# A change to a kernel

A Trainium2 kernel in raw Bass. Each change is traced through the code before it is run; then its result is given, and at the end why.

## The inputs

The reference program's inputs, by name, type and shape:

~~~text
x: float32 [8, 112, 256]
ctx_1024: float32 [8, 375, 256]
g_xattn: float32 [2]
g_ffn: float32 [2]
L0_xattn_Wq: float32 [256, 256]
L0_xattn_Wkv: float32 [256, 512]
L0_xattn_Wp: float32 [256, 256]
L0_xattn_bp: float32 [256]
L0_xattn_ln_g: float32 [16]
L0_xattn_ln_b: float32 [16]
L0_ffn_weight: float32 [256, 256]
L0_ffn_aux_weight1: float32 [256, 256]
L0_ffn_aux_weight2: float32 [256, 256]
L0_ffn_bias: float32 [256]
L1_xattn_Wq1: float32 [256, 512]
L1_xattn_Wk1: float32 [256, 512]
L1_xattn_Wv1: float32 [256, 512]
L1_xattn_Wk2: float32 [256, 512]
L1_xattn_Wv2: float32 [256, 512]
L1_xattn_Wo: float32 [512, 256]
L1_xattn_bo: float32 [256]
L1_ffn_gate_w: float32 [8, 256]
L1_ffn_gate_up_proj: float32 [8, 2048, 256]
L1_ffn_down_proj: float32 [8, 256, 1024]
~~~

## The kernel

This version passes the check below. Parts that the changes do not touch are left out, as marked.

~~~python
import itertools
import numpy as np
import concourse.bass as bass
from concourse import mybir
from contextlib import ExitStack
F = mybir.dt.float32
FR = mybir.dt.float32r
I32 = mybir.dt.int32
U32 = mybir.dt.uint32
ALU = mybir.AluOpType
ACT = mybir.ActivationFunctionType
AX = mybir.AxisListType
NB, NQ, NC, D = 8, 112, 375, 256
H0, H1 = 16, 8
NT = NB * NQ
# ... lines 16 to 21 stand in the diff
    def put(self, stage, *i):
        self.total[stage] = self.total.get(stage, 0) + 1
        self.ordinal[(stage, *i)] = self.total[stage]
        self.entries.append((stage, *i))
# ... lines 26 to 29 left out
        self.eng, self.met = eng, [{}]
    def wait_ge(self, sem, value):
        if self.met[-1].get(sem.name, 0) < value:
            self.eng.wait_ge(sem, value)
            self.met[-1][sem.name] = value
# ... lines 35 to 43 left out
NQUAD = NB * H0 // 4
# ... lines 45 to 48 left out
    if stage in ("wo", "f2"):
        return "res", i[0] % NB, 2 if stage == "f2" else 1 if i[0] < NB else 3
    if stage in ("kp", "v"):
# ... lines 52 to 90 left out
def attention_order():
    order, timed = Order(), []
    TQ, TP, TL = 5.5, 6.4, 4.4
    T1 = TQ * NQUAD + 4
    def at(time, *entry):
# ... lines 96 to 104 left out
    for k, stage in enumerate(("ff0", "ff0c", "ff1", "ff1c", "ff2", "ff2c")):
        at((9.5, 11.7, 16.5, 19.7, 21.5, 24.7)[k], stage)
    for q in range(NQUAD):
        for d, stage in QUAD:
# ... lines 109 to 115 left out
        for d, stage in PAIR_LAST if last else PAIR:
# ... lines 117 to 126 left out
def expert_order():
    order = Order()
    put = order.put
# ... lines 130 to 139 left out
    for i in range(len(units) + 2):
        if i < len(units):
            x, dc = units[i]
            put("up", x, dc)
            if dc == 2 and x + 1 < NE:
                put("xin", x + 1)
                if x + 2 < NE:
                    put("pair", x + 2)
        if 1 <= i <= len(units):
            put("hid", *units[i - 1])
        if i >= 2:
# ... lines 151 to 157 stand in the diff
                    for c in range(3):
                        put("load", p + 3, c)
        if i < len(units) and dc >= 1 and x + 1 < NE:
            put("split", x + 1, 2 * dc - 2)
            put("split", x + 1, 2 * dc - 1)
    put("far")
    return order
def build(nc, A, out):
    ctx = ExitStack()
    with ctx:
        def sb(name, shape, dt=F):
            return ctx.enter_context(nc.sbuf_tensor(name, shape, dt))
        sems = {}
        def s(name):
            if name not in sems:
                sems[name] = ctx.enter_context(nc.semaphore("s_" + name))
            return sems[name]
        def overlay(size, *groups):
            made = {}
            for group in groups:
                with ExitStack() as own:
                    for name, n, dt in group:
                        made[name] = own.enter_context(nc.sbuf_tensor(name, [128, n], dt))
            sb(groups[0][0][0] + "_all", [128, size])
            return made
# ... lines 183 to 189 stand in the diff
        rstd = sb("rstd", [NQ, NB])
        mhalf = sb("mhalf", [128, 48])
        gt = sb("gt", [128, 4])
        tg = sb("tg", [128, 4])
# ... lines 194 to 201 stand in the diff
                    [("WR0", 6144, F), ("_3", 6144, F), ("WR1", 6144, F), ("_4", 6144, F), ("WR2", 6144, F)],
                    [("WL0", 6144, FR), ("WH0", 6144, FR), ("WL1", 6144, FR), ("WH1", 6144, FR), ("WL2", 6144, FR)])
        S2, HTf = overlay(4096, [("S2", 4096, F)], [("HTf", 4096, FR)]).values()
        def tile(name, *shape):
            a = B[name][0:shape[0], :]
            if len(shape) == 3:
                a = a.rearrange("p (a b) -> p a b", a=shape[1])
# ... lines 209 to 215 stand in the diff
        kraw = tile("kraw", 125, 2, 512)
# ... lines 217 to 225 left out
        XTf, XTo = overlay(1792, [("XT", 1792, F)], [("XTo", 1536, FR)]).values()
        XT = XTf[:, :].rearrange("p (a b) -> p a b", a=2)
# ... lines 228 to 230 left out
        FW = [cols(2048 + 512 * i, 2, 256) for i in range(3)]
# ... lines 232 to 235 left out
        PT = PF[:, 2048:4736].rearrange("p (a b) -> p a b", a=6)
# ... lines 237 to 242 left out
        sv = sb("sv", [125, 2, 32])
        sr = sb("sr", [125, 2, 32])
        rd = sb("rd", [NQ, 16])
        ob, aw, aT = S2[:, 512:960], S2[0:NQ, 1024:1536], S2[:, 1536:1984]
        FT, FC = (S2[:, o:o + 512].rearrange("p (a b) -> p a b", a=2) for o in (2048, 2560))
# ... lines 248 to 254 stand in the diff
        ebase = sb("ebase", [NQ, NE])
# ... lines 256 to 263 stand in the diff
        HT = HTf[:, 0:3072].rearrange("p (j v n) -> p j v n", j=3, v=2)
        HTo = (HTf[:, 3072:4096], XTo[:, 0:1024])
        XGT = XGf[:, :].rearrange("p (j v n) -> p j v n", j=2, v=2)
        XGTo = XTo[:, 1024:1536].rearrange("p (v n) -> p v n", v=2)
# ... lines 268 to 274 stand in the diff
        bank_use, uses, empty = {}, [0, 0, 0], [-1, -1, -1]
        for entry in order.entries:
# ... lines 277 to 305 left out
            w.wait_ge(s("av0"), 4 * (NB - 1 + b))
# ... lines 307 to 313 stand in the diff
            def take(*entry):
# ... lines 315 to 318 left out
            for stage, *i in order.entries:
                if stage == "xt":
                    b, r = i
                    bk = take(stage, b, r)
                    w.wait_ge(s("pool0"), ID_SET)
# ... lines 324 to 374 left out
                elif stage == "S0":
# ... lines 376 to 380 left out
                        for sem_, v in emptied(*(("spk", b, j) for j in range(3)), ("spq", b)):
                            w.wait_ge(sem_, v)
                    for g in range(4):
                        rows = slice(32 * g, 32 * g + 32)
# ... lines 385 to 394 left out
                elif stage == "st":
# ... lines 396 to 399 left out
                    for sem_, v in emptied(("qt2", q)):
                        w.wait_ge(sem_, v)
                    for j, g in itertools.product(range(3), range(4)):
                        rows = slice(32 * g, 32 * g + 32)
# ... lines 404 to 489 left out
                elif stage == "S":
# ... lines 491 to 500 left out
                    for k, (qv, kv) in enumerate(((0, 0), (0, 1), (1, 0))):
                        for z in range(2):
                            rows = slice(64 * z, 64 * z + 64)
# ... lines 504 to 529 left out
                        for sem_, v in emptied(*(("v1", b, j) for j in range(4))):
# ... lines 531 to 596 left out
        def tensor_experts(e, w):
# ... lines 598 to 603 left out
            count = counts(e, w)
            for stage, *i in moe.entries:
                if stage == "xin":
                    x, = i
                    u, j = pair_use[(stage, x)], x % 2
                    bk = PAIRS[u % 3][0]
# ... lines 610 to 616 stand in the diff
                    t.then_inc(s("xin"), 1)
# ... lines 618 to 632 left out
                elif stage == "down":
# ... lines 634 to 637 left out
                    for t_ in range(2):
# ... lines 639 to 645 left out
                        t.then_inc(s("down"), 1)
                elif stage == "over":
                    x, = i
                    with e.If(count[x] > 256):
                        w.met.append(dict(w.met[-1]))
# ... lines 651 to 657 stand in the diff
                elif stage == "far":
                    with e.If(count[NE] > 384):
                        w.met.append(dict(w.met[-1]))
                        for x in range(NE):
                            with e.If(count[x] > 384):
                                w.met.append(dict(w.met[-1]))
                                pairs_out(w, NE - 1)
                                w.wait_ge(s("yc0"), NE)
# ... lines 666 to 672 stand in the diff
                        w.met.pop()
        def counts(e, w):
            w.wait_ge(s("cnt"), 1)
            return [e.value_load(cnt[0:1, x:x + 1], min_val=0, max_val=NT) for x in range(NE + 1)]
# ... lines 677 to 680 left out
        def skipped(e, sem, before, by):
            with e.Else():
                if before:
                    e.wait_ge(sem, before)
                e.sem_inc(sem, by)
        def tensor_tile(e, w, W, k):
            pe, act, dve = s("tile_pe"), s("tile_act"), s("tile_dve")
# ... lines 688 to 730 left out
        def vector_attention(e, w):
            for stage, *i in order.entries:
# ... lines 733 to 746 left out
                elif stage == "stats":
# ... lines 748 to 750 left out
                    e.bn_stats(st[:, b, :], X[:, b, :]).then_inc(s("stats"), 1)
                    w.wait_ge(s("stats"), k - 1)
                    e.bn_aggr(mv[:, b, :], st[:, b, :]).then_inc(s("stats"), 1)
                elif stage == "norm":
                    b, r = i
                    if r == 0:
# ... lines 757 to 763 stand in the diff
                    for sem_, v in emptied(("kp", b, p, 0)):
# ... lines 765 to 767 left out
                    e.tensor_reduce(ss[:, p, :], sq[:, p, :].rearrange("p (h d) -> p h d", d=16), AX.X,
                                    ALU.add).then_inc(s("kss"), 1)
                elif stage == "ksc":
                    b, p = i
                    w.wait_ge(s("sr"), 2 * o_("kss", b, p))
                    w.wait_ge(s("pool0"), KN1_SET)
# ... lines 774 to 840 left out
                elif stage == "res":
                    b, r = i
                    src = ("f2", b) if r == 2 else ("wo", b if r == 1 else NB + b)
# ... lines 844 to 867 left out
        def keys_copy(e, w, b, j):
# ... lines 869 to 872 left out
            dst = KT[b % 2][:, :, j * 125:(j + 1) * 125]
            src = ps[:, bank("spk", b, j), 0:500].rearrange("p (g n) -> p g n", g=4)
# ... lines 875 to 878 left out
            t.then_inc(bank_sem("spk", b, j), 1)
        def pt_copy(e, w, n, f, z):
# ... lines 881 to 887 left out
            dst, src = PT[0:125, 2 * (p % 3) + z, 0:wd], ps[0:125, 2 + z, 0:wd]
# ... lines 889 to 892 left out
        def vector_route(e, w, stage, b):
# ... lines 894 to 899 left out
                e.tensor_reduce(q["mx"], ps[0:NQ, bk, 0:8], AX.X, ALU.max).then_inc(s("rmax"), 1)
                w.wait_ge(s("rmax"), b + 1)
                e.tensor_scalar(r["t"], ps[0:NQ, bk, 0:8], q["mx"], None, ALU.subtract).then_inc(bank_sem("rt0", b), 1)
            elif stage == "rt2":
# ... lines 904 to 909 left out
                w.wait_ge(s("rconst"), 4)
                first_of(e, w, c + 3, r["p"], q["v1"], r["e1"], q["a"], r["o1"])
                w.wait_ge(s("rchain"), c + 7)
                e.scalar_tensor_tensor(r["p2"], r["o1"], -2.0, r["p"], ALU.mult, ALU.add).then_inc(s("rchain"), 1)
            elif stage == "rt3":
                first_of(e, w, c + 8, r["p2"], q["v2"], r["e2"], q["b"], r["o2"])
                w.wait_ge(s("rchain"), c + 12)
                e.tensor_tensor(r["m"], r["o1"], r["o2"], ALU.add).then_inc(s("rchain"), 1)
            elif stage == "rt4":
                e.tensor_tensor(q["s1"], q["v1"], q["v2"], ALU.add).then_inc(s("rchain"), 1)
# ... lines 920 to 927 stand in the diff
                if b == 0:
                    w.wait_ge(s("rconst"), 5)
# ... lines 930 to 932 left out
                e.tensor_tensor(r["u"], ps[0:NQ, bk, 0:8], base_[:, k, :], ALU.add).then_inc(s("rchain"), 1)
                e.tensor_tensor(base_[:, j, :], ps[0:NQ, bk, 8:16], base_[:, k, :],
                                ALU.add).then_inc(bank_sem("rt4", b), 1)
                at = c + 18
# ... lines 937 to 942 left out
                    e.tensor_copy(i_[:, b:b + 1], s_).then_inc(s("rchain"), 1)
# ... lines 944 to 946 left out
            e.tensor_reduce(v, src, AX.X, ALU.max).then_inc(s("rchain"), 1)
            w.wait_ge(s("rchain"), at + 1)
            e.scalar_tensor_tensor(eq, src, v, dec[:, :], ALU.is_equal, ALU.mult).then_inc(s("rchain"), 1)
            w.wait_ge(s("rchain"), at + 2)
            e.tensor_reduce(mx, eq, AX.X, ALU.max).then_inc(s("rchain"), 1)
            w.wait_ge(s("rchain"), at + 3)
            e.tensor_scalar(oh, eq, mx, None, ALU.is_equal).then_inc(s("rchain"), 1)
        def vector_experts(e, w):
# ... lines 955 to 963 left out
            count = counts(e, w)
            for stage, *i in moe.entries:
# ... lines 966 to 969 left out
                elif stage == "xin":
# ... lines 971 to 973 left out
                    e.tensor_tensor(XGT[:, j, 1, :], ps[:, PAIRS[u % 3][0], :], f_(XGT[:, j, 0, :]),
                                    ALU.subtract).then_inc(s(f"pair{u % 3}"), 1)
                elif stage == "up":
# ... lines 977 to 979 left out
                    w.wait_ge(s("silu"), n + 1)
# ... lines 981 to 987 stand in the diff
                elif stage == "down" and i[1] == 3:
                    x, k = i[0], 2 * (i[0] % 2)
# ... lines 990 to 996 stand in the diff
                        w.met.append(dict(w.met[-1]))
                        vector_tile(e, w, x)
                        w.met.pop()
                    skipped(e, s("tile_dve"), 5 * x, 5)
                elif stage == "far":
                    with e.If(count[NE] > 384):
                        w.met.append(dict(w.met[-1]))
                        for x in range(NE):
                            with e.If(count[x] > 384):
                                w.met.append(dict(w.met[-1]))
                                for c in range(6):
                                    cs = slice(c * 1024, (c + 1) * 1024)
                                    w.wait_ge(s("far_wh"), 6 * x + c + 1)
# ... lines 1010 to 1024 stand in the diff
            e.tensor_tensor(XGTo[:, 1, :], ps[:, 5, 0:256], f_(XGTo[:, 0, :]), ALU.subtract).then_inc(dve, 1)
            for q in range(2):
                w.wait_ge(pe, 6 * k + 2 + q)
                w.wait_ge(act, 6 * k + 2 + q)
                e.tensor_tensor(HS[:, q * 512:(q + 1) * 512], SG[:, q, :], ps[:, 2 * q + 1, :], ALU.mult).then_inc(dve, 1)
            for q, bk in ((0, 4), (1, 7)):
                o = slice(q * 512, (q + 1) * 512)
                w.wait_ge(act, 6 * k + 4 + q)
                e.tensor_tensor(HTo[1][:, o], ps[:, bk, :], f_(HTo[0][:, o]), ALU.subtract).then_inc(dve, 1)
        def split_low(e, w, x, c):
            cs = slice(c * 1024, (c + 1) * 1024)
            w.wait_ge(s("wh"), 6 * x + c + 1)
            e.tensor_tensor(WL[x % 3][:, cs], WR[x % 3][:, cs], f_(WH[x % 2][:, cs]),
# ... lines 1038 to 1054 stand in the diff
            e.dma_start(G, A["lng16"].partition_broadcast(NQ)).then_inc(s("in_g"), 16)
            e.dma_start(Bt, A["lnb16"].partition_broadcast(NQ)).then_inc(s("in_bt"), 16)
# ... lines 1057 to 1060 left out
            e.activation(tg[:, :], gt[:, :], ACT.Tanh).then_inc(s("act0"), 1)
        def scalar_attention(e, w):
            for stage, *i in order.entries:
                if stage == "xtc":
                    b, r = i
                    w.wait_ge(s("xt"), o_("xt", b, r))
# ... lines 1067 to 1072 stand in the diff
                    w.wait_ge(s("dve0"), PS_SET)
# ... lines 1074 to 1077 left out
                    e.activation(kraw[:, p, :], ps[0:125, bank("kp", b, p, 0), :], ACT.Copy).then_inc(bank_sem("kp", b, p, 0), 1)
                elif stage == "vc":
                    b, p = i
                    w.wait_ge(s("v"), o_("vc", b, p))
                    w.wait_ge(s("pool0"), V0_SET)
# ... lines 1083 to 1095 left out
                    e.activation(QA[b % 2], ps[:, bank("spq", b), 0:448], ACT.Copy).then_inc(bank_sem("spq", b), 1)
# ... lines 1097 to 1103 left out
                                 ACT.Copy).then_inc(bank_sem("qt2", q), 1)
# ... lines 1105 to 1111 left out
                elif stage in ("ff0c", "ff1c", "ff2c"):
                    src = stage[:3]
                    dst = {"ff0": FT, "ff1": FC, "ff2": FW[0]}[src]
# ... lines 1115 to 1118 left out
                elif stage == "k1c":
# ... lines 1120 to 1126 left out
                    e.activation(KK[buf][:, 2 * f, 0:487], ps[:, bk, 0:487], ACT.Copy).then_inc(s("k1a"), 1)
                elif stage == "q1c":
# ... lines 1129 to 1132 left out
                        w.wait_ge(s("scores"), scores_of(n - 2))
# ... lines 1134 to 1140 stand in the diff
                    b, j = i
                    n, rows = NB + b, NQ if j == 0 else 125
                    w.wait_ge(s("v1"), o_("v1", b, j))
# ... lines 1144 to 1147 left out
                    e.activation(VV[b % 2][0:rows, j, :], ps[0:rows, bank("v1", b, j), :],
                                 ACT.Copy).then_inc(bank_sem("v1", b, j), 1)
# ... lines 1150 to 1189 left out
        def scalar_experts(e, w):
# ... lines 1191 to 1194 left out
            count = counts(e, w)
            for stage, *i in moe.entries:
# ... lines 1197 to 1214 left out
                elif stage == "hid":
                    n = 4 * i[0] + i[1]
                    w.wait_ge(*pair_done("up", *i))
                    if n >= 3:
                        w.wait_ge(s("down"), 2 * (n - 2))
                    e.activation(HT[:, n % 3, 0, :], H32[:, n % 2, :], ACT.Copy).then_inc(s("hhi"), 1)
                elif stage == "down" and i[1] == 3:
                    x, k = i[0], 2 * (i[0] % 2) + 1
# ... lines 1223 to 1229 stand in the diff
                        w.met.append(dict(w.met[-1]))
# ... lines 1231 to 1237 stand in the diff
                    with e.If(count[NE] > 384):
                        w.met.append(dict(w.met[-1]))
                        for x in range(NE):
                            with e.If(count[x] > 384):
# ... lines 1242 to 1244 left out
                                for c in range(6):
                                    cs = slice(c * 1024, (c + 1) * 1024)
# ... lines 1247 to 1253 stand in the diff
                                e.sem_inc(s("tile_act"), 24)
                                if x:
# ... lines 1256 to 1262 stand in the diff
            for q in range(2):
                w.wait_ge(pe, 6 * k + 2 + q)
                e.activation(SG[:, q, :], ps[:, 2 * q, :], ACT.Silu).then_inc(act, 1)
            for q, bk in ((0, 4), (1, 7)):
# ... lines 1267 to 1273 stand in the diff
            if x >= 2:
                w.wait_ge(s("down"), 8 * (x - 1))
            e.activation(WH[x % 2][:, cs], WR[x % 3][:, cs], ACT.Copy).then_inc(s("wh"), 1)
        def pool_start(e, w):
            e.memset(ident[:, :], 0.0).then_inc(s("pool0"), 1)
            w.wait_ge(s("pool0"), 1)
# ... lines 1280 to 1291 stand in the diff
                if stage == "rs0":
                    bs = slice(1, NB) if i[0] else slice(0, 1)
                    w.wait_ge(s("stats0"), 2 * bs.stop)
                    e.tensor_scalar(ve[:, bs], mv[:, bs, 1], EPS, None, ALU.add).then_inc(s("rstd0"), 1)
                    w.wait_ge(s("rstd0"), 2 * i[0] + 1)
                    e.tensor_tensor(rstd[:, bs], ve[:, bs], mhalf[0:NQ, bs], ALU.pow).then_inc(s("rstd0"), 1)
# ... lines 1298 to 1301 left out
                    e.tensor_scalar(ve[:, b:b + 1], mv[:, b, 1:2], EPS, None, ALU.add).then_inc(s("rstd"), 1)
# ... lines 1303 to 1325 left out
                elif stage == "rconst":
                    e.iota(ebi[:, 0, :], pattern=[[NT, NE]], base=0, channel_multiplier=0).then_inc(s("rconst"), 1)
                    e.iota(ebi[:, 1, :], pattern=[[-1, NE]], base=NE, channel_multiplier=0).then_inc(s("rconst"), 1)
                    w.wait_ge(s("rconst"), 1)
                    e.tensor_copy(ebase[:, :], ebi[:, 0, :]).then_inc(s("rconst"), 1)
                    w.wait_ge(s("rconst"), 2)
                    e.tensor_copy(dec[:, :], ebi[:, 1, :]).then_inc(s("rconst"), 1)
                    w.wait_ge(s("rconst"), 3)
                    e.tensor_copy(base_[:, 0, :], ebase[:, :]).then_inc(s("rconst"), 1)
                    w.wait_ge(s("ksc"), order.total["ksc"])
                    e.memset(ones[:, :], 1.0).then_inc(s("rconst"), 1)
# ... lines 1337 to 1342 stand in the diff
                    for z in range(2):
                        k = 2 * (p % 2) + z
                        e.tensor_scalar(P[:, k, 0:487], P[:, k, 0:487], rinv[:, k:k + 1], None,
                                        ALU.mult).then_inc(s("psc"), 1)
                elif stage == "split" and i[1] % 2:
                    split_low(e, w, *i)
                elif stage == "rt5":
# ... lines 1350 to 1380 stand in the diff
            e.dma_start(Wkv[:, :, :], pk("L0_xattn_Wkv")).then_inc(s("in_Wkv"), 16)
            e.dma_start(X[:, 0:2, :], A["x"][0:2].rearrange("b p d -> p b d")).then_inc(s("in_x0"), 16)
            for what in ("in_Wkv", "in_ct0", "in_Wq"):
                w.wait_ge(s(what), 16)
            e.dma_start(CT[:, :, 375:750], pk("ctxT")[:, :, 375:750]).then_inc(s("in_ct1"), 16)
            e.dma_start(X[:, 2:NB, :], A["x"][2:NB].rearrange("b p d -> p b d")).then_inc(s("in_x"), 16)
            e.dma_start(CT[:, :, 750:3000], pk("ctxT")[:, :, 750:3000]).then_inc(s("in_ct2"), 16)
# ... lines 1388 to 1395 left out
            e.dma_start(GW[:, :, :], pk("gate_wT")).then_inc(s("in_GW"), 16)
# ... lines 1397 to 1406 stand in the diff
                    x, c = i
                    w.wait_ge(s("v1"), order.total["v1"])
# ... lines 1409 to 1411 left out
                    if x == 2:
                        w.wait_ge(s("scores"), scores_of(2 * NB - 1))
                        w.wait_ge(s("wo"), order.total["wo"])
                    if x >= 3:
                        w.wait_ge(s("down"), 8 * (x - 2))
                    src = A["dwnT"][x] if c == 2 else A["gupT"][x, :, c * 2048:(c + 1) * 2048]
                    e.dma_start(WR[x % 3][:, c * 2048:(c + 1) * 2048], src).then_inc(s(f"wg{x % 3}{c}"), 16)
                elif stage == "pair":
                    x, = i
                    w.wait_ge(s("scatter"), 32 * NB)
                    for t_ in range(2):
                        k = 2 * (x % 2) + t_
# ... lines 1424 to 1453 stand in the diff
                        for x in range(NE):
# ... lines 1455 to 1484 stand in the diff
        @block.sync
# ... lines 1486 to 1492 left out
        def _(e):
            w = Engine(e)
# ... lines 1495 to 1501 stand in the diff
            scalar_start(e, w)
# ... lines 1503 to 1538 left out
~~~

## The check

Each version is built for the chip and then run in the instruction-level simulator with its race detector on. The run must end, and the outputs must be finite and agree with the reference within bounds. A version can fail by a data race, a semaphore race, a deadlock, NaN or inf, wrong values, a read of memory that it has not written, or a refusal by the build. The simulator fills memory that was never written with NaN and refuses most reads of bytes that still belong to an earlier tile.

## Change 1, to the kernel above

~~~diff
--- before.py
+++ after.py
@@ -16,6 +16,7 @@
 NE, NI = 8, 1024
 KT1 = [(0, 112), (112, 125), (237, 125), (362, 125)]
 EPS = 1e-5
+ROW = D + 2
 class Order:
     def __init__(self):
         self.entries, self.ordinal, self.total = [], {}, {}
@@ -151,7 +152,9 @@
             p, pdc = units[i - 2]
             put("down", p, pdc)
             if pdc == 3:
+                put("sent", p)
                 put("over", p)
+                put("oversent", p)
                 if p + 1 < NE:
                     put("ahead", p + 1)
                 if p + 3 < NE:
@@ -183,7 +186,7 @@
         ps = ctx.enter_context(nc.psum_tensor("ps", [128, 8, 512], F))
         ident = sb("ident", [128, 128])
         X = sb("X", [NQ, NB, D])
-        XN = sb("XN", [NQ, NB, D])
+        XN = sb("XN", [NQ, NB, ROW])
         st = sb("st", [NQ, NB, 6])
         mv = sb("mv", [NQ, NB, 2])
         ve = sb("ve", [NQ, NB])
@@ -194,8 +197,8 @@
         w1n = ("Wq1", "Wk1", "Wv1", "Wk2", "Wv2")
         B = overlay(30720,
                     [("CT", 6000, F)] + [(n, 1024, F) for n in w1n] +
-                    [("KT0", 1504, F), ("QA0", 448, F), ("QB0", 448, F), ("V00", 1536, F), ("ZT", 1024, F),
-                     ("_0", 2784, F), ("KN0", 2048, F), ("KN1", 2048, F), ("kraw", 1024, F), ("KT1", 1504, F),
+                    [("KT0", 1504, F), ("QA0", 448, F), ("QB0", 448, F), ("V00", 1536, F), ("ZT", 1032, F),
+                     ("_0", 2776, F), ("KN0", 2048, F), ("KN1", 2048, F), ("kraw", 1024, F), ("KT1", 1504, F),
                      ("QA1", 448, F), ("QB1", 448, F), ("V01", 1536, F), ("GB", 512, F), ("_5", 1264, F), ("WO", 1024, F)],
                     [("_1", 11120, F), ("KK0", 3904, FR), ("QL0", 896, FR), ("_6", 896, F), ("VV0", 2048, F), ("_2", 3088, F),
                      ("KK1", 3904, FR), ("QL1", 896, FR), ("_7", 896, F), ("VV1", 2048, F)],
@@ -209,7 +212,7 @@
             if len(shape) == 4:
                 a = a.rearrange("p (a b c) -> p a b c", a=shape[1], b=shape[2])
             return a
-        CT, ZT = tile("CT", 128, 2, 3000), tile("ZT", 128, 1024)
+        CT, ZT = tile("CT", 128, 2, 3000), tile("ZT", 128, 4 * ROW)
         KT = [tile(f"KT{i}", 128, 4, 376) for i in range(2)]
         QA, QB = ([tile(f"{n}{i}", 128, 448) for i in range(2)] for n in ("QA", "QB"))
         KN = [tile(f"KN{i}", 125, 4, 512) for i in range(2)]
@@ -248,7 +251,7 @@
         tt = sb("tt", [NQ, 2, D])
         G, Bt = (B["GB"][0:NQ, i * 256:(i + 1) * 256] for i in range(2))
         R = {n: sb("r_" + n, [NQ, NB, NE]) for n in ("p", "e1", "o1", "e2", "o2", "p2", "m", "t", "u")}
-        r1 = {n: sb("q_" + n, [NQ, NB]) for n in ("mx", "z", "v1", "v2", "a", "b", "w1", "w2", "s1", "s2", "d")}
+        r1 = {n: sb("q_" + n, [NQ, NB]) for n in ("mx", "z", "v1", "v2", "a", "b", "s1", "s2", "d")}
         i1, i2 = sb("i1", [NQ, NB], U32), sb("i2", [NQ, NB], U32)
         cnt = sb("cnt", [NQ, NE + 1], I32)
         dec = sb("dec", [NQ, NE])
@@ -256,8 +259,19 @@
         base_ = sb("base", [NQ, 2, NE])
         ebi = sb("ebi", [NQ, 2, NE], I32)
         tri, ones = sq[0:NQ, 0, 0:NQ], sq[0:NQ, 1, 0:NQ]
-        xs = nc.dram_tensor("xs", [NE * NT, D], F).ap()
-        ys = nc.dram_tensor("ys", [NE * NT, D], F).ap()
+        XN2 = B["_2"][0:NQ, 0:NB * ROW].rearrange("p (a b) -> p a b", a=NB)
+        EX = sb("EX", [128, NE, 3, 2])
+        own, own_i, rows_f, rows_i = (sb(n, [128, NE, 3], d) for n, d in
+                                      (("own", F), ("own_i", I32), ("rows_f", F), ("rows_i", I32)))
+        Y2 = B["WR2"][0:NQ, 0:NB * 512].rearrange("p (b c d) -> p b c d", b=NB, c=2)
+        xs = nc.dram_tensor("xs", [NE * NT, ROW], F).ap()
+        ys = nc.dram_tensor("ys", [2 * NT + NE * 3 * 128 + 1, D], F).ap()
+        def weight(x, t_):
+            return EX[:, x, t_, 0:1]
+        def result_rows(x, t_):
+            return bass.IndirectOffsetOnAxis(ap=rows_i[:, x, t_:t_ + 1], axis=0)
+        def scatter(e, rows, src):
+            return e.indirect_dma_start(ys, rows, src, None)
         PTf = PF[:, 1536:5120]
         HS = PTf[:, 0:1024]
         SG, H32 = (PTf[:, o:o + 1024].rearrange("p (a b) -> p a b", a=2) for o in (1024, 2048))
@@ -268,7 +282,6 @@
         YSo = PTf[:, 3072:3328]
         YS = cols(2048, 4, 256)
         XG = PF[:, 0:1280].rearrange("p (a b) -> p a b", a=5)
-        Y2 = XTf[:, 0:1024].rearrange("p (a b) -> p a b", a=4)
         order, moe = attention_order(), expert_order()
         o_ = order.n
         place = {entry: k for k, entry in enumerate(order.entries)}
@@ -307,7 +320,7 @@
         def split_done(x, c):
             return s("wl_pool" if c % 2 else "wl_dve"), 3 * x + c // 2 + 1
         ONES_SET, PS_SET, ZT_SET, KV_SET, Q_SET, G_SET = 2, 5, 4, 11, 17, 19
-        ID_SET, MH_SET, V0_SET, KN1_SET = 2, 3, 7, 9
+        ID_SET, MH_SET, V0_SET, KN1_SET = 2, 3, 8, 10
         def heads(tile_):
             return tile_.rearrange("p (h d) -> p h d", d=32)
         def tensor_attention(e, w):
@@ -610,7 +623,7 @@
                     if u >= 3:
                         w.wait_ge(s(f"pair{u % 3}"), u // 3)
                     for t_ in range(2):
-                        w.wait_ge(s(f"xg{2 * j + t_}"), 16 * (x // 2 + 1))
+                        w.wait_ge(s(f"xg{2 * j + t_}"), 32 * (x // 2 + 1))
                         for k in range(2):
                             t = e.transpose(ps[:, bk, k * 256 + t_ * 128:k * 256 + t_ * 128 + 128],
                                             XG[:, 2 * j + t_, k * 128:(k + 1) * 128], ident[:, :])
@@ -651,7 +664,7 @@
                         pairs_out(w, x)
                         w.wait_ge(s("yc0"), x + 1)
                         w.wait_ge(s("yc1"), x + 1)
-                        w.wait_ge(s("xg4"), 16 * (x + 1))
+                        w.wait_ge(s("xg4"), 32 * (x + 1))
                         tensor_tile(e, w, (WH[x % 2], WL[x % 3]), x)
                         w.met.pop()
                     skipped(e, s("tile_pe"), 6 * x, 6)
@@ -666,7 +679,7 @@
                                 w.wait_ge(s("yc1"), NE)
                                 w.wait_ge(s("far_wl"), 6 * (x + 1))
                                 for k in range(4):
-                                    w.wait_ge(s("far_x"), 16 * (4 * x + k + 1))
+                                    w.wait_ge(s("far_x"), 32 * (4 * x + k + 1))
                                     tensor_tile(e, w, (WH[0], WL[0]), NE + 4 * x + k)
                                 w.met.pop()
                             skipped(e, s("tile_pe"), 6 * (NE + 4 * x), 24)
@@ -757,7 +770,7 @@
                         w.wait_ge(s("rstd0"), 4 if b else 2)
                     else:
                         w.wait_ge(s("rstd"), 2 * o_("stats", b, r))
-                    e.tensor_scalar(XN[:, b, :], X[:, b, :], mv[:, b, 0:1], rstd[:, b:b + 1], ALU.subtract,
+                    e.tensor_scalar(XN[:, b, 0:D], X[:, b, :], mv[:, b, 0:1], rstd[:, b:b + 1], ALU.subtract,
                                     ALU.mult).then_inc(s("norm"), 1)
                 elif stage == "kss":
                     b, p = i
@@ -920,8 +933,9 @@
                 w.wait_ge(s("rchain"), c + 14)
                 e.reciprocal(q["s2"], q["s1"]).then_inc(s("rchain"), 1)
                 w.wait_ge(s("rchain"), c + 15)
-                e.tensor_tensor(q["w1"], q["v1"], q["s2"], ALU.mult).then_inc(s("rchain"), 1)
-                e.tensor_tensor(q["w2"], q["v2"], q["s2"], ALU.mult).then_inc(s("rchain"), 1)
+                for to, v in ((XN, "v1"), (XN2, "v2")):
+                    e.scalar_tensor_tensor(to[:, b, D:D + 1], q[v], q["s2"], tg[0:NQ, 3:4], ALU.mult,
+                                           ALU.mult).then_inc(s("rchain"), 1)
             else:
                 k, j, bk = b % 2, 1 - b % 2, bank("rt4", b)
                 w.wait_ge(s("rt4"), b + 1)
@@ -981,7 +995,12 @@
                     e.tensor_tensor(H32[:, n % 2, :], SG[:, n % 2, :], ps[:, PAIRS[u % 3][1], :],
                                     ALU.mult).then_inc(s(f"pair{u % 3}"), 1)
                 elif stage == "hid":
-                    n = 4 * i[0] + i[1]
+                    x, n = i[0], 4 * i[0] + i[1]
+                    if i[1] == 1:
+                        for k in (2 * (x % 2), 2 * (x % 2) + 1):
+                            w.wait_ge(s(f"xg{k}"), 32 * (x // 2 + 1))
+                        w.wait_ge(s("xg4"), 32 * (x + 1))
+                        rows_of(e, w, x, slice(0, 3), 2 * x)
                     w.wait_ge(s("hhi"), n + 1)
                     e.tensor_tensor(HT[:, n % 3, 1, :], H32[:, n % 2, :], f_(HT[:, n % 3, 0, :]),
                                     ALU.subtract).then_inc(s("hid"), 1)
@@ -990,7 +1009,7 @@
                     w.wait_ge(s("down"), 2 * (4 * x + 3) + 1)
                     if x >= 2:
                         w.wait_ge(s(f"y{k}"), 16 * (x // 2))
-                    e.tensor_copy(YS[:, k, :], ps[:, 5, 0:256]).then_inc(s("yc0"), 1)
+                    e.tensor_scalar(YS[:, k, :], ps[:, 5, 0:256], weight(x, 0), None, ALU.mult).then_inc(s("yc0"), 1)
                 elif stage == "over":
                     x, = i
                     with e.If(count[x] > 256):
@@ -1010,15 +1029,26 @@
                                     e.tensor_tensor(WL[0][:, cs], WR[0][:, cs], f_(WH[0][:, cs]),
                                                     ALU.subtract).then_inc(s("far_wl"), 1)
                                 for k in range(4):
+                                    w.wait_ge(s("far_x"), 32 * (4 * x + k + 1))
+                                    rows_of(e, w, x, slice(2, 3), 2 * (NE + 4 * x + k))
                                     vector_tile(e, w, NE + 4 * x + k)
                                 w.met.pop()
                             with e.Else():
+                                e.wait_ge(s("rows"), 2 * (NE + 4 * x))
+                                e.sem_inc(s("rows"), 8)
                                 e.wait_ge(s("tile_dve"), 5 * (NE + 4 * x))
                                 e.sem_inc(s("tile_dve"), 20)
                                 if x:
                                     e.wait_ge(s("far_wl"), 6 * x)
                                 e.sem_inc(s("far_wl"), 6)
                         w.met.pop()
+        def rows_of(e, w, x, t, at):
+            given = EX[:, x, t, 1].bitcast(I32)
+            w.wait_ge(s("rconst"), 11)
+            e.scalar_tensor_tensor(rows_f[:, x, t], given, 0.0, own[:, x, t], ALU.is_equal,
+                                   ALU.mult).then_inc(s("rows"), 1)
+            w.wait_ge(s("rows"), at + 1)
+            e.tensor_tensor(rows_i[:, x, t], rows_f[:, x, t], given, ALU.add).then_inc(s("rows"), 1)
         def vector_tile(e, w, k):
             pe, act, dve = s("tile_pe"), s("tile_act"), s("tile_dve")
             w.wait_ge(act, 6 * k + 1)
@@ -1038,17 +1068,10 @@
                             ALU.subtract).then_inc(split_done(x, c)[0], 1)
         def vector_combine(e, w):
             for b in range(NB):
-                s0, s1 = 2 * b % 4, (2 * b + 1) % 4
-                w.wait_ge(s(f"g{s0}"), 16 * (b // 2 + 1))
-                e.tensor_scalar(tt[:, b % 2, :], Y2[0:NQ, s0, :], r1["w1"][:, b:b + 1], None,
-                                ALU.mult).then_inc(s("comb"), 1)
-                w.wait_ge(s("comb"), 3 * b + 1)
-                w.wait_ge(s(f"g{s1}"), 16 * (b // 2 + 1))
-                e.scalar_tensor_tensor(tt[:, b % 2, :], Y2[0:NQ, s1, :], r1["w2"][:, b:b + 1], tt[:, b % 2, :],
-                                       ALU.mult, ALU.add).then_inc(s("comb"), 1)
-                w.wait_ge(s("comb"), 3 * b + 2)
-                e.scalar_tensor_tensor(X[:, b, :], tt[:, b % 2, :], tg[0:NQ, 3:4], X[:, b, :], ALU.mult,
-                                       ALU.add).then_inc(s("comb"), 1)
+                w.wait_ge(s(f"in_y{b}"), 16)
+                for c in range(2):
+                    w.wait_ge(s("comb"), 2 * b + c)
+                    e.tensor_tensor(X[:, b, :], X[:, b, :], Y2[:, b, c, :], ALU.add).then_inc(s("comb"), 1)
         def scalar_start(e, w):
             e.dma_start(CT[:, :, 0:375], A["ctxT"].rearrange("(k p) n -> p k n", p=128)[:, :, 0:375]).then_inc(s("in_ct0"), 16)
             e.dma_start(Wq0[:, :, :], A["L0_xattn_Wq"].rearrange("(k p) n -> p k n", p=128)).then_inc(s("in_Wq"), 16)
@@ -1067,6 +1090,9 @@
                     e.activation(XT[:, :, b * NQ:(b + 1) * NQ],
                                  ps[:, bank("xt", b, r), 0:2 * NQ].rearrange("p (k n) -> p k n", k=2),
                                  ACT.Copy).then_inc(bank_sem("xt", b, r), 1)
+                    if r == 3:
+                        w.wait_ge(s("rconst"), 9)
+                        e.activation(XN2[:, b, 0:D], XN[:, b, 0:D], ACT.Copy).then_inc(s("xn2"), 1)
                 elif stage == "kq":
                     b, p = i
                     w.wait_ge(s("kp"), o_("kq", b, p))
@@ -1134,7 +1160,6 @@
                     else:
                         first_layer_left(w, b)
                         w.wait_ge(s("zero_xs"), 16 * 14)
-                        w.wait_ge(s("zero_ys"), 16 * 14)
                     e.activation(QL[buf][:, 0, :, :], ps[:, bk, 0:448].rearrange("p (f n) -> p f n", f=4), ACT.Copy,
                                  scale=0.125).then_inc(s("q1a"), 1)
                 elif stage == "v1c":
@@ -1223,7 +1248,7 @@
                     w.wait_ge(s("down"), 2 * (4 * x + 3) + 2)
                     if x >= 2:
                         w.wait_ge(s(f"y{k}"), 16 * (x // 2))
-                    e.activation(YS[:, k, :], ps[:, 6, 0:256], ACT.Copy).then_inc(s("yc1"), 1)
+                    e.activation(YS[:, k, :], ps[:, 6, 0:256], ACT.Copy, scale=weight(x, 1)).then_inc(s("yc1"), 1)
                 elif stage == "over":
                     x, = i
                     with e.If(count[x] > 256):
@@ -1231,7 +1256,7 @@
                         pairs_out(w, x)
                         if x:
                             w.wait_ge(s("tile_y"), 16 * x)
-                        scalar_tile(e, w, x)
+                        scalar_tile(e, w, x, x)
                         w.met.pop()
                     skipped(e, s("tile_act"), 6 * x, 6)
                 elif stage == "far":
@@ -1247,7 +1272,7 @@
                                     e.activation(WH[0][:, cs], WR[0][:, cs], ACT.Copy).then_inc(s("far_wh"), 1)
                                 for k in range(4):
                                     w.wait_ge(s("tile_y"), 16 * (NE + 4 * x + k))
-                                    scalar_tile(e, w, NE + 4 * x + k)
+                                    scalar_tile(e, w, NE + 4 * x + k, x)
                                 w.met.pop()
                             with e.Else():
                                 e.wait_ge(s("tile_act"), 6 * (NE + 4 * x))
@@ -1256,7 +1281,7 @@
                                     e.wait_ge(s("far_wh"), 6 * x)
                                 e.sem_inc(s("far_wh"), 6)
                         w.met.pop()
-        def scalar_tile(e, w, k):
+        def scalar_tile(e, w, k, x):
             pe, act = s("tile_pe"), s("tile_act")
             w.wait_ge(pe, 6 * k + 1)
             e.activation(XGTo[:, 0, :], ps[:, 5, 0:256], ACT.Copy).then_inc(act, 1)
@@ -1267,7 +1292,7 @@
                 w.wait_ge(pe, 6 * k + 4 + q)
                 e.activation(HTo[0][:, q * 512:(q + 1) * 512], ps[:, bk, :], ACT.Copy).then_inc(act, 1)
             w.wait_ge(pe, 6 * k + 6)
-            e.activation(YSo, ps[:, 6, 0:256], ACT.Copy).then_inc(act, 1)
+            e.activation(YSo, ps[:, 6, 0:256], ACT.Copy, scale=weight(x, 2)).then_inc(act, 1)
         def split_high(e, w, x, c):
             cs = slice(c * 1024, (c + 1) * 1024)
             w.wait_ge(s(f"wg{x % 3}{c // 2}"), 16 * (x // 3 + 1))
@@ -1280,12 +1305,13 @@
             e.affine_select(out=ident[:, :], in_=ident[:, :], compare_op=ALU.not_equal, fill=1.0, base=0,
                             pattern=[[-1, 128]], channel_multiplier=1).then_inc(s("pool0"), 1)
             e.memset(mhalf[:, :], -0.5).then_inc(s("pool0"), 1)
+            e.memset(YSo, 0.0).then_inc(s("pool0"), 1)
             for k in range(2):
                 e.memset(V0[k], 0.0).then_inc(s("pool0"), 1)
-                w.wait_ge(s("pool0"), 4 + 2 * k)
+                w.wait_ge(s("pool0"), 5 + 2 * k)
                 e.memset(V0[k].rearrange("p b (h d) -> p (b h) d", d=32)[:, :, 16:17], 1.0).then_inc(s("pool0"), 1)
             e.memset(KN[1], 0.0).then_inc(s("pool0"), 1)
-            w.wait_ge(s("pool0"), 8)
+            w.wait_ge(s("pool0"), 9)
             e.memset(KN[1][:, 0:3, :].rearrange("p t (h d) -> p (t h) d", d=32)[:, :, 16:17], 1.0).then_inc(s("pool0"), 1)
         def pool_attention(e, w):
             for stage, *i in order.entries:
@@ -1337,6 +1363,16 @@
                     w.wait_ge(s("rconst"), 6)
                     e.affine_select(out=tri[:, :], in_=ones[:, :], compare_op=ALU.is_ge, fill=0.0, base=-1,
                                     pattern=[[1, NQ]], channel_multiplier=-1).then_inc(s("rconst"), 1)
+                    w.wait_ge(s("qt2"), NQUAD)
+                    w.wait_ge(s("spk"), order.total["spk"])
+                    w.wait_ge(s("spq"), NB)
+                    for k, to in enumerate((XN, XN2)):
+                        e.iota(to[:, :, D + 1:ROW].bitcast(I32), pattern=[[NQ, NB], [0, 1]], base=1 + k * NT,
+                               channel_multiplier=1).then_inc(s("rconst"), 1)
+                    e.iota(own_i[:, :, :], pattern=[[384, NE], [128, 3]], base=1 + 2 * NT,
+                           channel_multiplier=1).then_inc(s("rconst"), 1)
+                    w.wait_ge(s("rconst"), 10)
+                    e.tensor_copy(own[:, :, :], own_i[:, :, :]).then_inc(s("rconst"), 1)
                 elif stage == "sc":
                     p = pair(*i)
                     w.wait_ge(s("rinv"), p + 1)
@@ -1350,31 +1386,43 @@
                     b, = i
                     w.wait_ge(s("norm"), o_("norm", b, 3))
                     w.wait_ge(s("zero_xs"), 16 * 14)
-                    w.wait_ge(s("zero_ys"), 16 * 14)
-                    for z, i_ in enumerate((i1, i2)):
+                    w.wait_ge(s("xn2"), b + 1)
+                    for z, (i_, rows) in enumerate(((i1, XN), (i2, XN2))):
                         w.wait_ge(s("rchain"), 24 * b + 21 + 3 * z)
-                        e.indirect_dma_start(xs, bass.IndirectOffsetOnAxis(ap=i_[:, b:b + 1], axis=0), XN[:, b, :],
+                        e.indirect_dma_start(xs, bass.IndirectOffsetOnAxis(ap=i_[:, b:b + 1], axis=0), rows[:, b, :],
                                              None).then_inc(s("scatter"), 16)
         def pool_experts(e, w):
             for stage, *i in moe.entries:
                 if stage == "split" and i[1] % 2:
                     split_low(e, w, *i)
-        def pool_combine(e, w):
-            for k in range(4):
-                w.wait_ge(s(f"y{k}"), 16 * (NE // 2))
-            w.wait_ge(s("tile_y"), 16 * NE)
-            w.wait_ge(s("cnt"), 1)
-            v = e.value_load(cnt[0:1, NE:NE + 1], min_val=0, max_val=NT)
-            with e.If(v > 384):
-                e.wait_ge(s("far_done"), 1)
-            w.wait_ge(s("rchain"), order.total["rt5"] * 24)
-            for b in range(NB):
-                for c, i_ in enumerate((i1, i2)):
-                    k = (2 * b + c) % 4
-                    if b >= 2:
-                        w.wait_ge(s("comb"), 3 * (b - 2) + 2)
-                    e.indirect_dma_start(Y2[0:NQ, k, :], None, ys,
-                                         bass.IndirectOffsetOnAxis(ap=i_[:, b:b + 1], axis=0)).then_inc(s(f"g{k}"), 16)
+                elif stage == "sent":
+                    x, = i
+                    w.wait_ge(s("rows"), 2 * x + 2)
+                    for t_ in range(2):
+                        k = 2 * (x % 2) + t_
+                        w.wait_ge(s(f"yc{t_}"), x + 1)
+                        scatter(e, result_rows(x, t_), YS[:, k, :]).then_inc(s(f"y{k}"), 16)
+                elif stage == "oversent":
+                    x, = i
+                    w.wait_ge(s("tile_act"), 6 * (x + 1))
+                    scatter(e, result_rows(x, 2), YSo).then_inc(s("tile_y"), 16)
+                elif stage == "far":
+                    count = counts(e, w)
+                    with e.If(count[NE] > 384):
+                        w.met.append(dict(w.met[-1]))
+                        for x in range(NE):
+                            with e.If(count[x] > 384):
+                                w.met.append(dict(w.met[-1]))
+                                for k in range(4):
+                                    n = NE + 4 * x + k
+                                    w.wait_ge(s("rows"), 2 * (n + 1))
+                                    w.wait_ge(s("tile_act"), 6 * (n + 1))
+                                    scatter(e, result_rows(x, 2), YSo).then_inc(s("tile_y"), 16)
+                                w.met.pop()
+                            with e.Else():
+                                e.wait_ge(s("tile_y"), 16 * (NE + 4 * x))
+                                e.sem_inc(s("tile_y"), 64)
+                        w.met.pop()
         def sync_start(e, w):
             def pk(name):
                 return A[name].rearrange("(k p) n -> p k n", p=128)
@@ -1397,10 +1445,9 @@
         def sync_attention(e, w):
             w.wait_ge(s("dve0"), ZT_SET)
             w.wait_ge(s("sc0"), 8)
-            for name, dst in (("zero_xs", xs), ("zero_ys", ys)):
-                dz = dst.rearrange("(p r) d -> p (r d)", p=128)
-                for k in range(14):
-                    e.dma_start(dz[:, k * 1024:(k + 1) * 1024], ZT).then_inc(s(name), 16)
+            dz = xs.rearrange("(p r) d -> p (r d)", p=128)
+            for k in range(14):
+                e.dma_start(dz[:, k * 4 * ROW:(k + 1) * 4 * ROW], ZT).then_inc(s("zero_xs"), 16)
         def sync_experts(e, w):
             for stage, *i in moe.entries:
                 if stage == "load":
@@ -1424,30 +1471,18 @@
                         if x >= 2:
                             w.wait_ge(s("xin"), x - 1)
                         row = x * NT + t_ * 128
-                        e.dma_start(XG[:, k, :], xs[row:row + 128, :]).then_inc(s(f"xg{k}"), 16)
+                        e.dma_start(XG[:, k, :], xs[row:row + 128, 0:D]).then_inc(s(f"xg{k}"), 16)
+                        e.dma_start(EX[:, x, t_, :], xs[row:row + 128, D:ROW]).then_inc(s(f"xg{k}"), 16)
                 elif stage == "ahead":
                     x, = i
                     if x >= 1:
-                        w.wait_ge(s("xg4"), 16 * x)
+                        w.wait_ge(s("xg4"), 32 * x)
+                        w.wait_ge(s("tile_pe"), 6 * (x - 1) + 1)
                     row = x * NT + 256
-                    e.dma_start(XG[:, 4, :], xs[row:row + 128, :]).then_inc(s("xg4"), 16)
-                elif stage == "down" and i[1] == 3:
-                    x, = i[:1]
-                    for t_ in range(2):
-                        k, row = 2 * (x % 2) + t_, x * NT + t_ * 128
-                        w.wait_ge(s(f"yc{t_}"), x + 1)
-                        e.dma_start(ys[row:row + 128, :], YS[:, k, :]).then_inc(s(f"y{k}"), 16)
-                elif stage == "over":
-                    x, = i
-                    if x == 0:
-                        count = counts(e, w)
-                    with e.If(count[x] > 256):
-                        w.met.append(dict(w.met[-1]))
-                        row = x * NT + 256
-                        w.wait_ge(s("tile_act"), 6 * (x + 1))
-                        e.dma_start(ys[row:row + 128, :], YSo).then_inc(s("tile_y"), 16)
-                        w.met.pop()
-                    skipped(e, s("tile_y"), 16 * x, 16)
+                    e.dma_start(XG[:, 4, :], xs[row:row + 128, 0:D]).then_inc(s("xg4"), 16)
+                    e.dma_start(EX[:, x, 2, :], xs[row:row + 128, D:ROW]).then_inc(s("xg4"), 16)
+                elif stage == "over" and i[0] == 0:
+                    count = counts(e, w)
                 elif stage == "far":
                     with e.If(count[NE] > 384):
                         w.met.append(dict(w.met[-1]))
@@ -1455,30 +1490,33 @@
                             with e.If(count[x] > 384):
                                 w.met.append(dict(w.met[-1]))
                                 w.wait_ge(s("down"), 8 * NE)
-                                w.wait_ge(s("xg4"), 16 * NE)
+                                w.wait_ge(s("xg4"), 32 * NE)
                                 for c in range(3):
                                     src = A["dwnT"][x] if c == 2 else A["gupT"][x, :, c * 2048:(c + 1) * 2048]
                                     e.dma_start(WR[0][:, c * 2048:(c + 1) * 2048], src).then_inc(s("far_w"), 16)
                                 for k in range(4):
                                     row, n = x * NT + 384 + 128 * k, NE + 4 * x + k
-                                    e.dma_start(XG[:, 4, :], xs[row:row + 128, :]).then_inc(s("far_x"), 16)
-                                    w.wait_ge(s("tile_act"), 6 * (n + 1))
-                                    e.dma_start(ys[row:row + 128, :], YSo).then_inc(s("tile_y"), 16)
+                                    w.wait_ge(s("tile_y"), 16 * n)
+                                    e.dma_start(XG[:, 4, :], xs[row:row + 128, 0:D]).then_inc(s("far_x"), 16)
+                                    e.dma_start(EX[:, x, 2, :], xs[row:row + 128, D:ROW]).then_inc(s("far_x"), 16)
                                 w.met.pop()
                             with e.Else():
-                                e.wait_ge(s("tile_y"), 16 * (NE + 4 * x))
-                                e.sem_inc(s("tile_y"), 64)
                                 if x:
-                                    e.wait_ge(s("far_x"), 64 * x)
+                                    e.wait_ge(s("far_x"), 128 * x)
                                     e.wait_ge(s("far_w"), 48 * x)
-                                e.sem_inc(s("far_x"), 64)
+                                e.sem_inc(s("far_x"), 128)
                                 e.sem_inc(s("far_w"), 48)
                         w.wait_ge(s("tile_y"), 16 * 5 * NE)
                         w.met.pop()
-                        e.sem_inc(s("far_done"), 1)
         def sync_combine(e, w):
+            for k in range(4):
+                w.wait_ge(s(f"y{k}"), 16 * (NE // 2))
+            w.wait_ge(s("tile_y"), 16 * NE)
             for b in range(NB):
-                w.wait_ge(s("comb"), 3 * (b + 1))
+                src = ys[1:1 + 2 * NT, :].rearrange("(c t) d -> t c d", c=2)[b * NQ:(b + 1) * NQ]
+                e.dma_start(Y2[:, b, :, :], src).then_inc(s(f"in_y{b}"), 16)
+            for b in range(NB):
+                w.wait_ge(s("comb"), 2 * (b + 1))
                 e.dma_start(out[b, :, :], X[:, b, :]).then_inc(s("out"), 16)
             w.wait_ge(s("out"), 16 * NB)
         block = ctx.enter_context(nc.Block())
@@ -1495,7 +1533,6 @@
             pool_start(e, w)
             pool_attention(e, w)
             pool_experts(e, w)
-            pool_combine(e, w)
         @block.scalar
         def _(e):
             w = Engine(e)
~~~

### Trace

1. Hunks in order.
- `ROW = D + 2` = 258. Order entries `sent` and `oversent` are added.
- XN becomes [112, 8, 258]. ZT grows to 1032 and `_0` shrinks to 2776. q_w1 and q_w2 go.
- New: XN2 in `_2`, EX, own, own_i, rows_f, rows_i. Y2 moves to WR2. xs is 258 wide; ys gets 2·NT + 3072 + 1 rows.
- V0_SET and KN1_SET rise by one. xg, xg4 and far_x count 32 per load.
- Routing weights go to column D of XN and XN2, and results are scaled at evacuation.
- `rows_of` and semaphore `rows` are added; `far` gets matching terms.
- Combine becomes two adds, with semaphore comb at 2 per b.
- Scalar copies XN to XN2 (xn2). Pool gains a YSo memset, three iotas, one copy, and all result scatters (y0–3, tile_y).
- Sync loads EX, waits tile_pe in `ahead`, no longer zeroes ys, and reads ys back through in_y0–7.

2. Shapes. xs has 8·896 = 7168 rows, 56 per partition of `dz`; 56·258 = 14448 = 14·1032, so 14 DMAs cover it. ys: tokens use rows 1..1792; own is 1793 + 384x + 128t + p, at most 4864, and the row count is 1792 + 3072 + 1 = 4865. The last row is in bounds.

3. Overlay offsets in floats. Group 1: CT and five weights end at 11120, KT0 12624, QA0 13072, QB0 13520, V00 15056, ZT 16088, `_0` 18864, KN0 20912, KN1 22960. `_0` still ends where it did. Group 2: KK0 ends 15024, QL0 15920, `_6` 16816, VV0 18864, then `_2`. XN2 takes 18864..20928, 2064 of 3088. It therefore lies on all of KN0, 16 floats of KN1, and part of WH1 (18432..24576). ZT still meets QL0, and q1c keeps its `zero_xs` wait.

4. Can XN2 be written while KN0 is in use? Before the iotas Pool waits for all ksc, then `qt2` NQUAD, `spk` total and `spq` NB. Scalar copies only after `rconst` 9. Counting: two early iotas, three copies, ones and affine give 7; the XN and XN2 iotas give 8 and 9; own_i 10; own 11. The wait of 10 before copying own is right. Vector's column-D write follows the router of the second layer, long after the key transposes on TensorE. The place of `rconst` in the order is left out, so whether Pool blocks too early there cannot be read; its needed consumers (rt2, xtc at r = 3) are late.

5. Can WH1 overwrite XN2 under a scatter? The first WH1 write is split(1, 0), issued at i = 1 after hid(0, 0). That needs up(0, 0), xin 0 and pair 0, and pair 0 has `w.wait_ge(s("scatter"), 32 * NB)`. The chain orders it. WR1 ends at 18432 and WR2 starts at 24576, so the loads miss XN2.

6. Scatter contents. rt4 writes weights as rchain increments c+16 and c+17; scatters wait 24b+21 and 24b+24. XN2 features wait `xn2` b+1, increments made in b order. Id columns are 1 + 112b + p, plus 896 for the second choice. The gate is now multiplied once into the weight, `q[v]·s2·tg`, replacing the gate in the old combine.

7. YSo is PF columns 4608..4864; PT ends at 4736 and its copies cover partitions 0:125. The memset fills what PT leaves unwritten. It is the fourth pool0 increment: V0 ones are then 6 and 8, KN1 9 and 10, matching the waits 5, 7, 9 and V0_SET 8, KN1_SET 10. ksc and vc wait for those, so later PT writes follow the memset.

8. EX counts. Pair x adds 16 + 16 to xg{k}; for x = 0, 2, 6 the waits are 32, 64, 128. Pair x+2 waits `xin` x+1, so xin x has already observed the full count; the extra Vector waiter cannot be met by mixed increments. xg4 for x = 0, 1, 7 is 32, 64, 256, with `ahead` waiting 32x first. Scalar reads `weight(x, 1)` after `down`, which follows TensorE's xg wait; `weight(x, 2)` follows its xg4 wait.

9. Is XG[:, 4] protected now that sync's tile_act wait is gone? `ahead` x waits `tile_pe` 6(x−1)+1, which Scalar also uses as the sign that the transposes are done, or the skip's 6x. Could this deadlock with Vector's hid(x, 1) wait on xg4? hid(x, 1) is at i = 4x+2; over(x−1) is at i = 4x+1 on every engine, so it comes first. No cycle appears.

10. Row indices. For x = 0, 1, 7 rows_of waits 2x+1 = 1, 3, 15 and ends at 16 after x = 7. Unused rows have id 0, so `given == 0` times own gives a private dump row; values stay below 2^24, exact in Vector's fp32 arithmetic. Pool waits `rows` 2x+2 before sending. int32 and fp32 inputs are all SBUF.

11. tile_y. Pool scatters even for skipped experts, so 0 and 1 may be in flight together. Can a wait at 16x pass on mixed completions? Before a taken x, only x scatters have been issued, since scatter x needs tile_act 6(x+1) from that very tile. 16x is all of them; the Trainium skill's DMA page warns of mixing only when a further DMA can fill the count. In `far`, sync waits 16n before reloading EX and XG, covering rows_i and YSo too; repeated own rows are serialised by the same wait. Else arms add 64, 8, 128, 48, 24.

12. Could Pool's `sent` stall needed splits? At i = 4p+5 it waits yc and tile_act of expert p, whose weights were split earlier. Vector, Scalar and TensorE reach that point without split p+2. No cycle.

13. Combine. y0–3 at 64 and tile_y at 128 mean every scatter has landed; with `far`, sync also waits 640. Y2 occupies 4096 of WR2's 6144; its last user is expert 5. Loads and destination are both [112, 2, 256], one semaphore each. comb waits 2b, 2b+1, output at 2b+2.

14. The new SBUF is below 1 KiB per partition, and the semaphore growth is a few names. Result scatter offsets are [128, 1] int32, DRAM target whole; activation scale and tensor_scalar pointers for the weights are [128, 1].

15. No fault follows from the printed lines. The riskiest new access is XN2 over KN0 and WH1, closed by the spk/spq/qt2 waits and by `32 * NB` on scatter. The hidden place of `rconst` and hidden uses of whole XN rows leave some doubt. The forecast is a pass.

Verdict before the run: it passes the check (chance of passing: 77 in 100).

### Result

The version failed with a data race.

~~~text
RaceCondition: Single-core race (core 0)
READ(WL1) without proper synchronization with prior op WRITE(WR1) that updates s_wg10 to 48, but this READ only waited on s_wg10 >= 32. The prior op is SDMA packets on HWDGE queue of SP (qSPDynamicHW) engines 0,1,2,3,4,5,6,7,8,9,10,11,12,13,14,15 (#94 on engine 0).
Prior Instruction I-259 :  SP DMACopy wait:S[s_down]>=40 out=[dt.float32@WR1_set:[[6144, 128], [1, 2048]]] in=[dt.float32@in_gupT_set+3670016:[[4096, 128], [1, 2048]]] queue=qSPDynamicHW mode=Copy oob_is_err=True cce_op=AluOpType.bypass single_packet=False ant_dge_precooked=True  update:S[s_wg10]+=16
Current Instruction I-10077 :  PE Matmult out=[dt.float32@ps_set:[[4096, 128], [1, 512]]] in=[dt.float32r@WL1_set:[[6144, 128], [1, 512]], dt.float32r@XTo_set+1024:[[1536, 128], [1, 128]]] start_tensor_calc=False stop_tensor_calc=False tile_size=(128, 128) tile_position=(0, 0) 
~~~

## Trying a fix

The message names SP's load into `WR1`, I-259, which waits only for `s_down` >= 40 and raises `s_wg10` to 48. From `8 * (x - 2)` that is x = 7. `WL1` is the overlay of `WR1`, and the reading Matmult takes `XTo`, so it is the overflow tile of expert 4 in `tensor_tile`, issued after that expert's down matmuls. Before the change, sync's `over` arm waited for `tile_act` 6(x+1) before the later `load`. Moving the scatter to Pool removed that wait; `ahead` supplies only `tile_pe` 6(x-1)+1, the transposes. The load needs `tile_pe` 6(x-2), the end of tile x-3; waiting there leaves Pool's scatters alone. `far` has the same slip: after tile k = 3 nothing holds the next expert's `WR[0]` load. It needs `tile_y` 16(NE+4x) first.

~~~diff
--- before.py
+++ after.py
@@ -1462,4 +1462,5 @@
                     if x >= 3:
                         w.wait_ge(s("down"), 8 * (x - 2))
+                        w.wait_ge(s("tile_pe"), 6 * (x - 2))
                     src = A["dwnT"][x] if c == 2 else A["gupT"][x, :, c * 2048:(c + 1) * 2048]
                     e.dma_start(WR[x % 3][:, c * 2048:(c + 1) * 2048], src).then_inc(s(f"wg{x % 3}{c}"), 16)
@@ -1492,4 +1493,5 @@
                                 w.wait_ge(s("down"), 8 * NE)
                                 w.wait_ge(s("xg4"), 32 * NE)
+                                w.wait_ge(s("tile_y"), 16 * (NE + 4 * x))
                                 for c in range(3):
                                     src = A["dwnT"][x] if c == 2 else A["gupT"][x, :, c * 2048:(c + 1) * 2048]
~~~

For x = 3, 4, 7 the new count is 6, 12, 30, reached when tile 0, 1 or 4 has issued and finished all its matmuls, or by its skip arm. Each such tile precedes the load in the order and needs nothing from it, so no cycle appears. In `far` the first count is 128, all eight ordinary scatters. No memory or semaphore is added. The remaining risk is a second fault behind the first, in the new scatters or readback. Chance of passing: 77 in 100.

The patched version passed the check.

The run confirms that the added `tile_pe` wait removes the race and lets the order finish in the simulator; the patched version was not run on a chip. It cures the fault by holding each load until the old tile's matmuls end, and it keeps the scatters on Pool. The `far` wait was not tested alone, and no message reports the fault there, which is read from the code. That wait also waits for scatters, where `tile_pe` 6(NE+4x) would free `WL[0]`, so it gives up that overlap.

## Why change 1 failed

A DMA may overwrite a buffer only after its last reader is done, under each name the overlay gives those bytes. `expert_order` puts `over` p ahead of `load` p + 3, so sync's wait before the YSo store once covered that reader too. In `far`, the `tile_act` wait of k = 3 did the same.

A chip would be harmed as well: per the Trainium skill's overview, engines synchronise only through semaphores, so new raw weights could replace `WL1` under the matmuls.

The trace in hindsight. Step 9 was too narrow. Of the removed wait it asked only "Is XG[:, 4] protected now that sync's tile_act wait is gone?" and found the new `tile_pe` 6(x−1)+1 enough. That holds for XG, but the removed wait also held back later sync DMAs, `load` p + 3 among them. No step visited that load's `down` wait. Step 9 itself described 6(x−1)+1 as the sign that the transposes are done, which already says the weight products are not.

The deciding lines were printed: `put("over", p)` before `put("load", p + 3, c)`, the removed wait, `w.wait_ge(s("down"), 8 * (x - 2))`, the tile's `WL[x % 3]`, and the overlay pairing WR1 with WL1. Step 5 checked WR1's end only against XN2. Step 12 followed the moved work on Pool and did not ask what sync could now do sooner. Step 11 checked sync's 16n wait in `far` for XG, EX, rows_i and YSo, but not the `WR[0]` load that stands before it. Step 15's "No fault follows from the printed lines" was therefore false. The arithmetic of steps 2, 3 and 8 holds.

To carry over. When a wait leaves an engine's program, list every later instruction there, DMAs included, and check that the remaining waits still cover the last use of the bytes it touches, under each overlaid name, not only the buffer the wait was written for.
